# A change to a kernel

A Trainium2 kernel in raw Bass for eight cores. Each change is traced through the code before it is run; then its result is given, and at the end why.

## The inputs

From the reference program:

~~~python
kernel_name = 'mk_adj_resnorm_d1_adj_r2_ba96ea'
_drawn_inputs = setup_inputs
def setup_inputs(seed: int=0):
    np.random.seed(seed)
    _w = jnp.asarray
    def _rec_inputs():
        import jax
        import jax.numpy as jnp
        _gk = jax.random.key(seed)
        x = 7.22e-05 + 1 * jax.random.normal(jax.random.fold_in(_gk, 1), (128, 64, 512), jnp.float32)
        _a = jax.random.bernoulli(jax.random.fold_in(_gk, 2), 0.0625, (64, 64))
        _a = jnp.logical_or(_a, jnp.eye(64, dtype=bool))
        _af = _a.astype(jnp.float32)
        adj = _af
        return (x, adj)
    x, adj = _rec_inputs()
    def _L0_gnn_setup():
        import jax, jax.numpy as jnp
        import numpy as np
        EPS = 1e-08
        def _row_stochastic_causal(A, causal_mask):
            A = A * causal_mask
            deg = jnp.maximum(A.sum(axis=-1, keepdims=True), EPS)
            return A / deg
        key = jax.random.key(seed)
        k = jax.random.split(key, 5)
        B, N, D = (4, 1024, 512)
        s = 1.0 / np.sqrt(D)
        h = jax.random.normal(k[0], (B, N, D), dtype=jnp.float32)
        W_lang = jax.random.normal(k[1], (D, D), dtype=jnp.float32) * s
        W_grav = jax.random.normal(k[2], (D, D), dtype=jnp.float32) * s
        W_V = jax.random.normal(k[3], (D, D), dtype=jnp.float32) * s
        W_O = jax.random.normal(k[4], (D, D), dtype=jnp.float32) * s
        causal_mask = jnp.tril(jnp.ones((N, N), dtype=jnp.float32))
        gate_logit = jnp.zeros((), jnp.float32)
        log_sigma = jnp.zeros((), jnp.float32)
        return {'h': h, 'causal_mask': causal_mask, 'W_lang': W_lang, 'W_grav': W_grav, 'W_V': W_V, 'W_O': W_O, 'gate_logit': gate_logit, 'log_sigma': log_sigma}
    _L0_gnn_all = _L0_gnn_setup()
    _L0_gnn_in = {k: v for k, v in _L0_gnn_all.items() if k in ('W_lang', 'W_grav', 'W_V', 'W_O', 'gate_logit', 'log_sigma')}
    del _L0_gnn_all
    return {'x': x, 'adj': adj, 'L0_gnn_W_lang': _L0_gnn_in['W_lang'], 'L0_gnn_W_grav': _L0_gnn_in['W_grav'], 'L0_gnn_W_V': _L0_gnn_in['W_V'], 'L0_gnn_W_O': _L0_gnn_in['W_O'], 'L0_gnn_gate_logit': _L0_gnn_in['gate_logit'], 'L0_gnn_log_sigma': _L0_gnn_in['log_sigma']}
def setup_inputs(seed=0):
    import zlib
    import numpy as np
    out = dict(_drawn_inputs(seed))
    spreads = {}
    factors = {}
    for name, (base, spread) in spreads.items():
        noise = np.random.default_rng([zlib.crc32(name.encode()), seed]).standard_normal(out[name].shape)
        drawn = base * np.exp(spread * noise) if base else spread * noise
        out[name] = jnp.asarray(drawn.astype(out[name].dtype))
    for name, factor in factors.items():
        out[name] = (out[name] * factor).astype(out[name].dtype)
    return out
~~~

## The kernel

This version passes the check below.

~~~python
from contextlib import ExitStack
import numpy as np
import concourse.bass as bass
from concourse import mybir
from concourse.alu_op_type import AluOpType as ALU
ACT = mybir.ActivationFunctionType
F32 = mybir.dt.float32
F32R = mybir.dt.float32r
AX_X = mybir.AxisListType.X
NCORES = 8
P = 128
EPS_DEG = 1e-8
EPS_LN = 1e-5
LANG, GRAV, VAL, OUT = range(4)
def adj_resnorm(nc, x, xT, wT_lang, wT_grav, w_v, wT_o, adj, gate_logit, log_sigma, out):
    GRAPHS, N, D = x.shape
    DC = D // P
    TILES = 4
    ROWS = TILES * P
    GROUPS = GRAPHS * N // ROWS
    HALF = D // 2
    LATE = GROUPS * TILES - 2
    HALVES = (slice(0, HALF), slice(HALF, D))
    RING = 4
    assert P == 2 * N and ROWS == D == 512 and GROUPS == 2 and DC == TILES
    order = [("z", g, w, j) for g in range(GROUPS) for w in (LANG, GRAV) for j in range(DC)]
    order += [("c", i) for i in range(DC)]
    order += [("v", 0, 0), ("v", 0, 1), ("out", 0, 0), ("v", 0, 2), ("out", 0, 1), ("v", 0, 3), ("out", 0, 2),
              ("v", 1, 0), ("out", 0, 3), ("v", 1, 1), ("out", 1, 0), ("v", 1, 2), ("out", 1, 1),
              ("v", 1, 3, 0), ("out", 1, 2), ("v", 1, 3, 1), ("out", 1, 3, 0), ("out", 1, 3, 1)]
    LAST = (1, TILES - 1)
    JOB = {name: i for i, name in enumerate(order)}
    HI_COUNT = {name: i + 1 for i, name in enumerate([n for n in order if n[0] != "out"])}
    x_rows = x.rearrange("(g t a) n d -> g t (a n) d", t=TILES, a=2)
    out_rows = out.rearrange("(g t a) n d -> g t (a n) d", t=TILES, a=2)
    with ExitStack() as ctx:
        def sb(name, shape, dt=F32):
            return ctx.enter_context(nc.sbuf_tensor(name, shape, dt))
        def ps(name, shape):
            return ctx.enter_context(nc.psum_tensor(name, shape, F32))
        def sem(name):
            return ctx.enter_context(nc.semaphore(name))
        ring = [ps(f"ring{i}", [P, D]) for i in range(RING)]
        gram = ps("gram", [P, TILES, 2, P])
        cross_T = ps("cross_T", [P, TILES, P])
        aux = ps("aux", [P, TILES * P])
        kT_ps = aux[:, :].rearrange("p (t n) -> p t n", n=P)
        spread_ps = aux[:, :].rearrange("p (t w m) -> p t w m", w=2, m=N)
        SPARE = {("z", 0, GRAV, 0): aux[:, :], ("z", 0, GRAV, 1): cross_T[:, :, :].rearrange("p t n -> p (t n)")}
        assert all(RING <= JOB[name] < RING + len(SPARE) for name in SPARE)
        stage = [sb(f"stage{i}", [P, DC, D]) for i in range(4)]
        W_SLOT, XT_SLOT, ROWS_SLOT = (0, 2, 0, 1), (1, 3), (2, 3)
        rows = [stage[s] for s in ROWS_SLOT]
        w_hi = [sb(f"w_hi{i}", [P, DC, D], F32R) for i in range(4)]
        w_lo = [sb(f"w_lo{i}", [P, DC, D], F32R) for i in range(4)]
        hT_hi = [sb(f"hT_hi{i}", [P, DC, ROWS], F32R) for i in range(GROUPS)]
        hT_lo = [sb(f"hT_lo{i}", [P, DC, ROWS], F32R) for i in range(GROUPS)]
        zT = [sb(f"zT{i}", [P, DC, 2, ROWS], F32R) for i in range(2)]
        c_hi, c_lo = w_hi[LANG], w_lo[LANG]
        v_hi, v_lo = w_hi[GRAV], w_lo[GRAV]
        zeros = sb("zeros", [P, 2 * P], F32R)
        ident = sb("ident", [P, P])
        ident_r = sb("ident_r", [P, P], F32R)
        ident_own = sb("ident_own", [P, N])
        adj_own = sb("adj_own", [P, N])
        not_eye = sb("not_eye", [P, N])
        mask = sb("mask", [P, N])
        same_graph = sb("same_graph", [P, P], F32R)
        scal = sb("scal", [P, 9])
        exponent_scale = sb("exponent_scale", [P, TILES])
        w_pair = sb("w_pair", [P, TILES, 2])
        minus_half = sb("minus_half", [P, TILES])
        plus_half = sb("plus_half", [P, TILES])
        ln_eps = sb("ln_eps", [P, 1])
        table_probe = sb("table_probe", [P, 1])
        cross = sb("cross", [P, TILES, 2, N], F32R)
        half_sym = sb("half_sym", [P, TILES, 2, N])
        sym = sb("sym", [P, TILES, 2, N])
        diag = sb("diag", [P, TILES, 2, N])
        lang0 = sb("lang0", [P, TILES, N])
        dist = sb("dist", [P, TILES, N])
        expd = sb("expd", [P, TILES, N])
        att = sb("att", [P, TILES, 2, N])
        att_s = sb("att_s", [P, TILES, 2, N])
        norm2 = sb("norm2", [P, TILES, 2])
        cols = sb("cols", [P, TILES, 2])
        cols_r = sb("cols_r", [P, 2, TILES, 2], F32R)
        cols_d = sb("cols_d", [P, 2, TILES, 2, N], F32R)
        clamped = sb("clamped", [P, TILES])
        exp_bias = sb("exp_bias", [P, TILES])
        rowsum = sb("rowsum", [P, TILES, 2])
        norm = sb("norm", [P, TILES])
        least_sum = sb("least_sum", [P, TILES, 2])
        deg = sb("deg", [P, TILES, 2])
        deg_r = sb("deg_r", [P, TILES, 2])
        factor = sb("factor", [P, TILES, 2])
        k_own = sb("k_own", [P, TILES, N])
        k_split = sb("k_split", [P, TILES, 2, N], F32R)
        kT_hi = sb("kT_hi", [P, TILES, P], F32R)
        kT_lo = sb("kT_lo", [P, TILES, P], F32R)
        stats = sb("stats", [P, GROUPS * TILES, 2, 6])
        moments = sb("moments", [P, GROUPS * TILES, 2])
        var_eps = sb("var_eps", [P, GROUPS * TILES])
        minus_mean = sb("minus_mean", [P, GROUPS * TILES])
        rstd = sb("rstd", [P, GROUPS * TILES])
        shift = sb("shift", [P, GROUPS * TILES])
        stage_loaded = [[sem(f"stage_loaded{i}_{c}") for c in range(DC)] for i in range(4)]
        first_loaded = [sem(f"first_loaded{h}") for h in range(2)]
        first_hi_ready = sem("first_hi_ready")
        rows_loaded = [sem(f"rows_loaded{g}") for g in range(GROUPS)]
        small_loaded = sem("small_loaded")
        out_stored = sem("out_stored")
        w_hi_ready = [sem(f"w_hi_ready{i}") for i in range(4)]
        w_lo_ready = [sem(f"w_lo_ready{i}") for i in range(4)]
        h_hi_ready = [sem(f"h_hi_ready{g}") for g in range(GROUPS)]
        h_lo_ready = [sem(f"h_lo_ready{g}") for g in range(GROUPS)]
        zeros_ready = sem("zeros_ready")
        consts = sem("consts")
        table_ready = sem("table_ready")
        own_ready = sem("own_ready")
        mask_ready = sem("mask_ready")
        scalars = sem("scalars")
        sigma_exp = sem("sigma_exp")
        ring_filled = sem("ring_filled")
        hi_written = sem("hi_written")
        ring_drained = sem("ring_drained")
        gram_filled = sem("gram_filled")
        cross_copied = sem("cross_copied")
        gram_read = sem("gram_read")
        cross_transposed = sem("cross_transposed")
        sym_ready = sem("sym_ready")
        lang0_ready = sem("lang0_ready")
        diag_ready = sem("diag_ready")
        cols_r_ready = sem("cols_r_ready")
        cols_d_ready = sem("cols_d_ready")
        clamp_ready = sem("clamp_ready")
        cols_ready = sem("cols_ready")
        norm_ready = sem("norm_ready")
        spread_filled = sem("spread_filled")
        lang_ready = sem("lang_ready")
        dist_ready = sem("dist_ready")
        exp_ready = sem("exp_ready")
        grav_ready = sem("grav_ready")
        sums_ready = sem("sums_ready")
        factor_ready = sem("factor_ready")
        scaled_ready = sem("scaled_ready")
        k_ready = sem("k_ready")
        k_hi_ready = sem("k_hi_ready")
        k_lo_ready = sem("k_lo_ready")
        kT_filled = sem("kT_filled")
        kT_hi_ready = sem("kT_hi_ready")
        kT_lo_ready = sem("kT_lo_ready")
        stats_ready = sem("stats_ready")
        moments_ready = sem("moments_ready")
        var_ready = sem("var_ready")
        minus_mean_ready = sem("minus_mean_ready")
        rstd_ready = sem("rstd_ready")
        shift_ready = sem("shift_ready")
        last_but_one_ready = sem("last_but_one_ready")
        last_ready = sem("last_ready")
        out_ready = [sem(f"out_ready{g}") for g in range(GROUPS)]
        def slot_of(job):
            return job if job < RING else job - len(SPARE)
        def job_in(slot):
            return slot if slot < RING else slot + len(SPARE)
        def bank(name):
            b = SPARE[name] if name in SPARE else ring[slot_of(JOB[name]) % RING]
            return b[:, 0:HALF] if name[0] in ("v", "out") and len(name) == 4 else b[:, :]
        def columns_of(name):
            return slice(name[3] * HALF, (name[3] + 1) * HALF) if len(name) == 4 else slice(0, D)
        def own(a, graph, *index):
            return a[(slice(graph * N, (graph + 1) * N), *index, slice(graph * N, (graph + 1) * N))]
        def over_tiles(a):
            return a[:, :].rearrange("p (t m) -> p t m", t=1).to_broadcast([P, TILES, N])
        def ident_over_tiles():
            return ident_own[:, :].rearrange("p (t m) -> p t m", t=1).to_broadcast([P, 2 * TILES, N])
        def per_row(a):
            return a.rearrange("p t (w m) -> p (t w) m", m=1).to_broadcast([P, 2 * TILES, N])
        def flat(a):
            return a.rearrange("p t w m -> p (t w) m")
        block = ctx.enter_context(nc.Block())
        @block.sync
        def _(sp):
            def load(slot, c, src):
                sp.dma_start(stage[slot][:, c, :], src).then_inc(stage_loaded[slot][c], 16)
            for c in range(DC):
                load(XT_SLOT[0], c, xT[0, c])
                if c > 0:
                    load(W_SLOT[LANG], c, wT_lang[c])
            for c in range(DC):
                load(W_SLOT[GRAV], c, wT_grav[c])
            for c in range(DC):
                load(XT_SLOT[1], c, xT[1, c])
            sp.wait_ge(w_lo_ready[LANG], DC)
            for c in range(DC):
                load(W_SLOT[VAL], c, w_v[c])
            sp.wait_ge(h_lo_ready[0], DC)
            for c in range(DC):
                load(W_SLOT[OUT], c, wT_o[c])
            sp.wait_ge(w_lo_ready[GRAV], DC)
            sp.dma_start(rows[0][:, :, :], x_rows[0].rearrange("t p d -> p t d")).then_inc(rows_loaded[0], 16)
            for a in range(2):
                sp.dma_start(adj_own[a * N:(a + 1) * N, :], adj).then_inc(small_loaded, 16)
            sp.dma_start(scal[:, 0:1], gate_logit.partition_broadcast(P)).then_inc(small_loaded, 16)
            sp.dma_start(scal[:, 1:2], log_sigma.partition_broadcast(P)).then_inc(small_loaded, 16)
            sp.wait_ge(h_lo_ready[1], DC)
            sp.dma_start(rows[1][:, 0:LAST[1], :],
                         x_rows[1, 0:LAST[1]].rearrange("t p d -> p t d")).then_inc(rows_loaded[1], 16)
            for g in range(GROUPS):
                for t in range(TILES):
                    if (g, t) == LAST:
                        continue
                    if g * TILES + t == LATE:
                        sp.wait_ge(last_but_one_ready, 1)
                    else:
                        sp.wait_ge(out_ready[g], t + 1)
                    sp.dma_start(out_rows[g, t], rows[g][:, t, :]).then_inc(out_stored, 16)
            g, t = LAST
            for half, cols_ in enumerate(HALVES):
                sp.wait_ge(last_ready, half + 1)
                sp.dma_start(out_rows[g, t][:, cols_], rows[g][:, t, cols_]).then_inc(out_stored, 16)
            sp.wait_ge(out_stored, 16 * (GROUPS * TILES + 1))
        @block.gpsimd
        def _(pool):
            pool.memset(ident[:, :], 0.0).then_inc(consts, 1)
            pool.memset(same_graph[:, :].bitcast(F32), 0.0).then_inc(consts, 1)
            pool.memset(minus_half[:, :], -0.5).then_inc(consts, 1)
            pool.memset(plus_half[:, :], 0.5).then_inc(consts, 1)
            pool.memset(ln_eps[:, :], EPS_LN).then_inc(consts, 1)
            pool.memset(least_sum[:, :, :], EPS_DEG).then_inc(consts, 1)
            pool.memset(kT_hi[:, :, :].bitcast(F32), 0.0).then_inc(consts, 1)
            pool.memset(kT_lo[:, :, :].bitcast(F32), 0.0).then_inc(consts, 1)
            pool.wait_ge(consts, 8)
            pool.affine_select(out=ident[:, :], in_=ident[:, :], compare_op=ALU.not_equal, fill=1.0,
                               base=0, pattern=[[-1, P]], channel_multiplier=1).then_inc(consts, 1)
            pool.wait_ge(own_ready, 4)
            pool.tensor_scalar(not_eye[:, :], ident_own[:, :], -1.0, 1.0, ALU.mult, ALU.add).then_inc(consts, 1)
            pool.wait_ge(consts, 10)
            pool.wait_ge(small_loaded, 64)
            pool.tensor_tensor(mask[:, :], adj_own[:, :], not_eye[:, :], ALU.mult).then_inc(mask_ready, 1)
            pool.wait_ge(scalars, 8)
            def norms(g):
                pool.wait_ge(diag_ready, g * 2 + 2)
                pool.tensor_tensor(exp_bias[:, :], norm2[:, :, GRAV], exponent_scale[:, :],
                                   ALU.mult).then_inc(cols_ready, 1)
                pool.tensor_scalar(clamped[:, :], norm2[:, :, LANG], EPS_DEG * EPS_DEG, None,
                                   ALU.max).then_inc(clamp_ready, 1)
                pool.tensor_copy(cols[:, :, GRAV], norm2[:, :, GRAV]).then_inc(cols_ready, 1)
                pool.wait_ge(clamp_ready, g + 1)
                pool.tensor_tensor(cols[:, :, LANG], clamped[:, :], minus_half[:, :],
                                   ALU.pow).then_inc(cols_ready, 1)
                pool.tensor_tensor(norm[:, :], clamped[:, :], plus_half[:, :], ALU.pow).then_inc(norm_ready, 1)
                pool.wait_ge(norm_ready, g * 2 + 1)
                pool.tensor_tensor(least_sum[:, :, LANG], norm[:, :], least_sum[:, :, GRAV],
                                   ALU.mult).then_inc(norm_ready, 1)
            norms(0)
            norms(1)
            for i in range(GROUPS * TILES):
                pool.wait_ge(moments_ready, i + 1)
                pool.tensor_tensor(var_eps[:, i:i + 1], moments[:, i, 1:2], ln_eps[:, :], ALU.add).then_inc(var_ready, 1)
                pool.wait_ge(var_ready, i + 1)
                pool.tensor_tensor(rstd[:, i:i + 1], var_eps[:, i:i + 1], minus_half[:, 0:1],
                                   ALU.pow).then_inc(rstd_ready, 1)
                if i < LATE:
                    pool.tensor_scalar(minus_mean[:, i:i + 1], moments[:, i, 0:1], -1.0, None,
                                       ALU.mult).then_inc(minus_mean_ready, 1)
                    pool.wait_ge(rstd_ready, i + 1)
                    pool.wait_ge(minus_mean_ready, i + 1)
                    pool.tensor_tensor(shift[:, i:i + 1], minus_mean[:, i:i + 1], rstd[:, i:i + 1],
                                       ALU.mult).then_inc(shift_ready, 1)
        @block.tensor
        def _(pe):
            def take(name):
                if JOB[name] >= RING and name not in SPARE:
                    pe.wait_ge(ring_drained, job_in(slot_of(JOB[name]) - RING) + 1)
            def split3(psum, pairs):
                n = 0
                for a_hi, a_lo, b_hi, b_lo in pairs:
                    for a, b in ((a_hi, b_hi), (a_hi, b_lo), (a_lo, b_hi)):
                        n += 1
                        last = pe.matmul(psum, a, b, start=(n == 1), stop=(n == 3 * len(pairs)))
                return last
            def warm_up(n):
                pe.wait_ge(zeros_ready, 1)
                for _ in range(n):
                    pe.matmul(gram[:, 0, :, :], zeros[:, 0:P], zeros[:, :], start=True, stop=True)
            def z_first():
                w, g = LANG, 0
                operands = ((w_hi, hT_hi), (w_hi, hT_lo), (w_lo, hT_hi))
                for c in range(DC - 1):
                    for n, (a, b) in enumerate(operands):
                        if (c, n) == (0, 0):
                            pe.wait_ge(first_hi_ready, 1)
                        else:
                            pe.wait_ge((w_hi_ready[w], h_lo_ready[g], w_lo_ready[w])[n], c + 1)
                        if n == 0:
                            pe.wait_ge(h_hi_ready[g], c + 1)
                        for j in range(DC):
                            if (c, n, j) == (0, 0, DC // 2):
                                pe.wait_ge(w_hi_ready[w], 1)
                            pe.matmul(bank(("z", g, w, j)), a[w][:, c, j * P:(j + 1) * P], b[g][:, c, :],
                                      start=(c == 0 and n == 0), stop=False)
                c = DC - 1
                pe.wait_ge(w_lo_ready[w], DC)
                pe.wait_ge(h_lo_ready[g], DC)
                for j in range(DC):
                    for n, (a, b) in enumerate(operands):
                        last = pe.matmul(bank(("z", g, w, j)), a[w][:, c, j * P:(j + 1) * P], b[g][:, c, :],
                                         start=False, stop=(n == 2))
                    last.then_inc(ring_filled, 1)
            def z_job(g, w, j):
                if j == 0:
                    pe.wait_ge(w_lo_ready[w], DC)
                    pe.wait_ge(h_lo_ready[g], DC)
                name = ("z", g, w, j)
                take(name)
                part = slice(j * P, (j + 1) * P)
                split3(bank(name), [(w_hi[w][:, c, part], w_lo[w][:, c, part], hT_hi[g][:, c, :], hT_lo[g][:, c, :])
                                    for c in range(DC)]).then_inc(ring_filled, 1)
            def c_job(i):
                if i == 0:
                    pe.wait_ge(w_lo_ready[VAL], DC)
                    pe.wait_ge(w_lo_ready[OUT], DC)
                name = ("c", i)
                take(name)
                part = slice(i * P, (i + 1) * P)
                split3(bank(name), [(w_hi[VAL][:, e, part], w_lo[VAL][:, e, part], w_hi[OUT][:, e, :],
                                     w_lo[OUT][:, e, :]) for e in range(DC)]).then_inc(ring_filled, 1)
            def v_job(name):
                _, g, t = name[:3]
                tile, cols_ = slice(t * P, (t + 1) * P), columns_of(name)
                take(name)
                for c in range(DC):
                    if JOB[name] == JOB["v", 0, 0]:
                        pe.wait_ge(ring_drained, JOB["c", c] + 1)
                    for n, (a, b) in enumerate(((hT_hi, c_hi), (hT_hi, c_lo), (hT_lo, c_hi))):
                        last = pe.matmul(bank(name), a[g][:, c, tile], b[:, c, cols_],
                                         start=(c == 0 and n == 0), stop=(c == DC - 1 and n == 2))
                last.then_inc(ring_filled, 1)
            def residual(name):
                _, g, t = name[:3]
                tile = slice(t * P, (t + 1) * P)
                take(name)
                cols_ = columns_of(name)
                first = cols_.start // P
                for i in range((cols_.stop - cols_.start) // P):
                    for n, a in enumerate((hT_hi, hT_lo)):
                        pe.matmul(bank(name)[:, i * P:(i + 1) * P], a[g][:, first + i, tile], ident_r[:, :],
                                  start=(i == 0 and n == 0), stop=False, skip_group_check=True)
            def out_job(name):
                _, g, t = name[:3]
                seeded = (g, t) == LAST
                cols_ = columns_of(name)
                if t == 0:
                    pe.wait_ge(kT_hi_ready, g * 2 + 2)
                    pe.wait_ge(kT_lo_ready, g * 2 + 2)
                if not seeded:
                    take(name)
                v_name = ("v",) + name[1:]
                pe.wait_ge(hi_written, HI_COUNT[v_name])
                for n, (a, b) in enumerate(((kT_hi, v_hi), (kT_lo, v_hi), (kT_hi, v_lo))):
                    if n == 2:
                        pe.wait_ge(ring_drained, JOB[v_name] + 1)
                    last = pe.matmul(bank(name), a[:, t, :], b[:, t, cols_], start=(n == 0 and not seeded),
                                     stop=(n == 2), skip_group_check=seeded)
                last.then_inc(ring_filled, 1)
            def grams(g, w):
                pe.wait_ge(ring_drained, JOB["z", g, w, DC - 1] + 1)
                if (g, w) != (0, LANG):
                    pe.wait_ge(gram_read, (g * 2 + w) * 2)
                for t in range(TILES):
                    tile = slice(t * P, (t + 1) * P)
                    for c in range(DC):
                        last = pe.matmul(gram[:, t, :, :], zT[w][:, c, 0, tile], zT[w][:, c, :, tile],
                                         start=(t % 2 == 0 and c == 0), stop=False, skip_group_check=True)
                    if t % 2 == 1:
                        last.then_inc(gram_filled, 1)
            def cross_transposes(g):
                if g == 0:
                    pe.wait_ge(own_ready, 5)
                pe.wait_ge(cross_copied, g * 4 + 4)
                for t in range(TILES):
                    last = pe.matmul(cross_T[:, t, :], cross[:, t, :, :].rearrange("p w m -> p (w m)"), ident_r[:, :],
                                     start=True, stop=True)
                last.then_inc(cross_transposed, 1)
            def spread(g):
                pe.wait_ge(cols_d_ready, g * 2 + 2)
                if g > 0:
                    pe.wait_ge(kT_lo_ready, g * 2)
                for part in range(2):
                    last = pe.matmul(aux[:, :], same_graph[:, :], cols_d[:, part].rearrange("p t w m -> p (t w m)"),
                                     start=(part == 0), stop=(part == 1))
                last.then_inc(spread_filled, 1)
            def k_transposes(g):
                pe.wait_ge(k_hi_ready, g + 1)
                pe.wait_ge(k_lo_ready, g + 1)
                for t in range(TILES):
                    last = pe.matmul(kT_ps[:, t, :], k_split[:, t, :, :].rearrange("p h m -> p (h m)"), ident_r[:, :],
                                     start=True, stop=True)
                last.then_inc(kT_filled, 1)
            warm_up(16)
            z_first()
            z_job(0, GRAV, 0)
            grams(0, LANG)
            z_job(0, GRAV, 1)
            z_job(0, GRAV, 2)
            z_job(0, GRAV, 3)
            z_job(1, LANG, 0)
            grams(0, GRAV)
            z_job(1, LANG, 1)
            cross_transposes(0)
            z_job(1, LANG, 2)
            z_job(1, LANG, 3)
            z_job(1, GRAV, 0)
            grams(1, LANG)
            spread(0)
            z_job(1, GRAV, 1)
            z_job(1, GRAV, 2)
            z_job(1, GRAV, 3)
            c_job(0)
            grams(1, GRAV)
            c_job(1)
            cross_transposes(1)
            k_transposes(0)
            c_job(2)
            c_job(3)
            v_job(("v", 0, 0))
            v_job(("v", 0, 1))
            spread(1)
            out_job(("out", 0, 0))
            v_job(("v", 0, 2))
            out_job(("out", 0, 1))
            v_job(("v", 0, 3))
            out_job(("out", 0, 2))
            v_job(("v", 1, 0))
            out_job(("out", 0, 3))
            k_transposes(1)
            v_job(("v", 1, 1))
            out_job(("out", 1, 0))
            v_job(("v", 1, 2))
            out_job(("out", 1, 1))
            v_job(("v", 1, 3, 0))
            out_job(("out", 1, 2))
            v_job(("v", 1, 3, 1))
            residual(("out", 1, 3, 0))
            residual(("out", 1, 3, 1))
            out_job(("out", 1, 3, 0))
            out_job(("out", 1, 3, 1))
        @block.scalar
        def _(act):
            def w_part(w, c):
                again = w != GRAV and not (w == VAL and c == 0)
                act.wait_ge(stage_loaded[W_SLOT[w]][c], 32 if again else 16)
                act.activation(w_hi[w][:, c, :], stage[W_SLOT[w]][:, c, :], ACT.Copy).then_inc(w_hi_ready[w], 1)
            def h_part(g, c):
                act.wait_ge(stage_loaded[XT_SLOT[g]][c], 16)
                act.activation(hT_hi[g][:, c, :], stage[XT_SLOT[g]][:, c, :], ACT.Copy).then_inc(h_hi_ready[g], 1)
            def hi(name, dst):
                act.wait_ge(ring_filled, JOB[name] + 1)
                act.activation(dst, bank(name), ACT.Copy).then_inc(hi_written, 1)
            def z_part(g, w, j):
                hi(("z", g, w, j), zT[w][:, j, 0, :])
            def c_part(i):
                hi(("c", i), c_hi[:, i, :])
            def v_part(name):
                hi(name, v_hi[:, name[2], columns_of(name)])
            def cross_copies(g, w):
                act.wait_ge(gram_filled, (g * 2 + w) * 2 + 2)
                for a in range(2):
                    act.activation(cross[a * N:(a + 1) * N, :, w, :], own(gram, a, slice(0, TILES), 1),
                                   ACT.Copy).then_inc(cross_copied, 1)
            def exps(g):
                act.wait_ge(cols_ready, g * 3 + 3)
                act.wait_ge(dist_ready, g + 1)
                for t in range(TILES):
                    act.activation(expd[:, t, :], dist[:, t, :], ACT.Exp, bias=exp_bias[:, t:t + 1],
                                   scale=scal[:, 7:8]).then_inc(exp_ready, 1)
            def k_part(g):
                act.wait_ge(k_ready, g + 1)
                act.activation(k_split[:, :, 0, :], k_own[:, :, :], ACT.Copy).then_inc(k_hi_ready, 1)
            def kT_part(g):
                act.wait_ge(kT_filled, g + 1)
                for part, (kT, ready) in enumerate(((kT_hi, kT_hi_ready), (kT_lo, kT_lo_ready))):
                    for a in range(2):
                        act.activation(own(kT, a, slice(0, TILES)),
                                       kT_ps[part * N:(part + 1) * N, :, a * N:(a + 1) * N],
                                       ACT.Copy).then_inc(ready, 1)
            def normalise(g, t):
                i = g * TILES + t
                act.wait_ge(shift_ready, i + 1)
                act.activation(rows[g][:, t, :], rows[g][:, t, :], ACT.Identity, bias=shift[:, i:i + 1],
                               scale=rstd[:, i:i + 1]).then_inc(out_ready[g], 1)
            for half, cols_ in enumerate(HALVES):
                act.dma_start(stage[W_SLOT[LANG]][:, 0, cols_], wT_lang[0][:, cols_]).then_inc(first_loaded[half], 16)
            act.wait_ge(zeros_ready, 1)
            act.activation(table_probe[:, :], zeros[:, 0:1].bitcast(F32), ACT.Copy).then_inc(table_ready, 1)
            for c in range(DC):
                h_part(0, c)
            for c in range(DC):
                w_part(GRAV, c)
            for j in range(DC):
                z_part(0, LANG, j)
            h_part(1, 0)
            h_part(1, 1)
            z_part(0, GRAV, 0)
            h_part(1, 2)
            h_part(1, 3)
            cross_copies(0, LANG)
            w_part(VAL, 0)
            w_part(VAL, 1)
            z_part(0, GRAV, 1)
            w_part(VAL, 2)
            w_part(VAL, 3)
            z_part(0, GRAV, 2)
            w_part(OUT, 0)
            w_part(OUT, 1)
            z_part(0, GRAV, 3)
            w_part(OUT, 2)
            w_part(OUT, 3)
            z_part(1, LANG, 0)
            cross_copies(0, GRAV)
            act.wait_ge(small_loaded, 64)
            act.activation(scal[:, 2:3], scal[:, 0:1], ACT.Exp, scale=-1.0).then_inc(sigma_exp, 1)
            act.activation(scal[:, 3:4], scal[:, 1:2], ACT.Exp).then_inc(sigma_exp, 1)
            z_part(1, LANG, 1)
            z_part(1, LANG, 2)
            z_part(1, LANG, 3)
            z_part(1, GRAV, 0)
            cross_copies(1, LANG)
            exps(0)
            z_part(1, GRAV, 1)
            z_part(1, GRAV, 2)
            k_part(0)
            z_part(1, GRAV, 3)
            c_part(0)
            cross_copies(1, GRAV)
            c_part(1)
            kT_part(0)
            c_part(2)
            c_part(3)
            v_part(("v", 0, 0))
            v_part(("v", 0, 1))
            exps(1)
            v_part(("v", 0, 2))
            k_part(1)
            v_part(("v", 0, 3))
            v_part(("v", 1, 0))
            kT_part(1)
            v_part(("v", 1, 1))
            normalise(0, 0)
            v_part(("v", 1, 2))
            normalise(0, 1)
            normalise(0, 2)
            v_part(("v", 1, 3, 0))
            normalise(0, 3)
            v_part(("v", 1, 3, 1))
            normalise(1, 0)
            normalise(1, 1)
        @block.vector
        def _(dve):
            def gate_and_sigma():
                dve.wait_ge(sigma_exp, 2)
                dve.tensor_scalar(scal[:, 4:5], scal[:, 2:3], 1.0, None, ALU.add).then_inc(scalars, 1)
                dve.tensor_tensor(scal[:, 6:7], scal[:, 3:4], scal[:, 3:4], ALU.mult).then_inc(scalars, 1)
                dve.wait_ge(scalars, 2)
                dve.reciprocal(scal[:, 5:6], scal[:, 4:5]).then_inc(scalars, 1)
                dve.reciprocal(scal[:, 8:9], scal[:, 6:7]).then_inc(scalars, 1)
                dve.wait_ge(scalars, 4)
                dve.tensor_scalar(scal[:, 7:8], scal[:, 8:9], -0.5, None, ALU.mult).then_inc(scalars, 1)
                dve.tensor_copy(w_pair[:, :, 0], scal[:, 5:6].to_broadcast([P, TILES])).then_inc(scalars, 1)
                dve.wait_ge(scalars, 6)
                dve.tensor_scalar(w_pair[:, :, 1], w_pair[:, :, 0], -1.0, 1.0, ALU.mult, ALU.add).then_inc(scalars, 1)
                dve.wait_ge(scalars, 7)
                dve.tensor_copy(exponent_scale[:, :], scal[:, 7:8].to_broadcast([P, TILES])).then_inc(scalars, 1)
            def lo(name, dst, hi_part):
                dve.wait_ge(hi_written, HI_COUNT[name])
                dve.tensor_tensor(dst, bank(name), hi_part.bitcast(F32), ALU.subtract).then_inc(ring_drained, 1)
            def w_part(w, c):
                dve.wait_ge(w_hi_ready[w], c + 1)
                dve.tensor_tensor(w_lo[w][:, c, :], stage[W_SLOT[w]][:, c, :], w_hi[w][:, c, :].bitcast(F32),
                                  ALU.subtract).then_inc(w_lo_ready[w], 1)
            def h_part(g, c):
                dve.wait_ge(h_hi_ready[g], c + 1)
                dve.tensor_tensor(hT_lo[g][:, c, :], stage[XT_SLOT[g]][:, c, :], hT_hi[g][:, c, :].bitcast(F32),
                                  ALU.subtract).then_inc(h_lo_ready[g], 1)
            def z_part(g, w, j):
                lo(("z", g, w, j), zT[w][:, j, 1, :], zT[w][:, j, 0, :])
            def c_part(i):
                lo(("c", i), c_lo[:, i, :], c_hi[:, i, :])
            def v_part(name):
                t, cols_ = name[2], columns_of(name)
                lo(name, v_lo[:, t, cols_], v_hi[:, t, cols_])
            def half_symmetric(g, w):
                dve.wait_ge(cross_copied, (g * 2 + w) * 2 + 2)
                for a in range(2):
                    dve.tensor_tensor(half_sym[a * N:(a + 1) * N, :, w, :], own(gram, a, slice(0, TILES), 0),
                                      cross[a * N:(a + 1) * N, :, w, :].bitcast(F32),
                                      ALU.add).then_inc(gram_read, 1)
            def symmetric(g):
                dve.wait_ge(gram_read, g * 4 + 4)
                dve.wait_ge(cross_transposed, g + 1)
                for w in (LANG, GRAV):
                    for a in range(2):
                        rows_a = slice(a * N, (a + 1) * N)
                        dve.tensor_tensor(sym[rows_a, :, w, :], cross_T[w * N:(w + 1) * N, :, rows_a],
                                          half_sym[rows_a, :, w, :], ALU.add).then_inc(sym_ready, 1)
                dve.wait_ge(sym_ready, g * 4 + 4)
            def cosines(g):
                if g == 0:
                    dve.wait_ge(mask_ready, 1)
                dve.scalar_tensor_tensor(out=lang0[:, :, :], in0=sym[:, :, LANG, :], scalar=0.0,
                                         in1=over_tiles(mask), op0=ALU.max, op1=ALU.mult).then_inc(lang0_ready, 1)
            def squared_norms(g):
                dve.tensor_tensor(flat(diag[:, :, :, :]), flat(sym[:, :, :, :]), ident_over_tiles(),
                                  ALU.mult).then_inc(diag_ready, 1)
                dve.wait_ge(diag_ready, g * 2 + 1)
                dve.tensor_reduce(norm2[:, :, :], diag[:, :, :, :], AX_X, ALU.add).then_inc(diag_ready, 1)
            def columns(g):
                dve.wait_ge(cols_ready, g * 3 + 3)
                dve.tensor_copy(cols_r[:, 0], cols[:, :, :]).then_inc(cols_r_ready, 1)
                dve.wait_ge(cols_r_ready, g * 2 + 1)
                dve.tensor_tensor(cols_r[:, 1], cols[:, :, :], cols_r[:, 0].bitcast(F32),
                                  ALU.subtract).then_inc(cols_r_ready, 1)
                dve.wait_ge(cols_r_ready, g * 2 + 2)
                for part in range(2):
                    dve.tensor_tensor(flat(cols_d[:, part]), ident_over_tiles(), per_row(cols_r[:, part].bitcast(F32)),
                                      ALU.mult).then_inc(cols_d_ready, 1)
            def distances(g):
                dve.wait_ge(spread_filled, g + 1)
                dve.scalar_tensor_tensor(out=dist[:, :, :], in0=sym[:, :, GRAV, :], scalar=-2.0,
                                         in1=spread_ps[:, :, GRAV, :], op0=ALU.mult,
                                         op1=ALU.add).then_inc(dist_ready, 1)
                dve.wait_ge(lang0_ready, g + 1)
                dve.tensor_tensor(att[:, :, LANG, :], lang0[:, :, :], spread_ps[:, :, LANG, :],
                                  ALU.mult).then_inc(lang_ready, 1)
            def gravity(g):
                dve.wait_ge(exp_ready, g * TILES + TILES)
                dve.scalar_tensor_tensor(out=att[:, :, GRAV, :], in0=expd[:, :, :], scalar=1.0,
                                         in1=over_tiles(mask), op0=ALU.min, op1=ALU.mult).then_inc(grav_ready, 1)
                dve.wait_ge(grav_ready, g + 1)
                dve.wait_ge(lang_ready, g + 1)
                dve.tensor_reduce(rowsum[:, :, :], att[:, :, :, :], AX_X, ALU.add).then_inc(sums_ready, 1)
                dve.wait_ge(norm_ready, g * 2 + 2)
                dve.wait_ge(sums_ready, g * 2 + 1)
                dve.tensor_tensor(deg[:, :, :], rowsum[:, :, :], least_sum[:, :, :], ALU.max).then_inc(sums_ready, 1)
                dve.wait_ge(sums_ready, g * 2 + 2)
                dve.reciprocal(deg_r[:, :, :], deg[:, :, :]).then_inc(factor_ready, 1)
                dve.wait_ge(factor_ready, g * 2 + 1)
                dve.tensor_tensor(factor[:, :, :], deg_r[:, :, :], w_pair[:, :, :],
                                  ALU.mult).then_inc(factor_ready, 1)
            def combine(g):
                dve.wait_ge(factor_ready, g * 2 + 2)
                dve.tensor_tensor(flat(att_s[:, :, :, :]), flat(att[:, :, :, :]), per_row(factor[:, :, :]),
                                  ALU.mult).then_inc(scaled_ready, 1)
                dve.wait_ge(scaled_ready, g + 1)
                dve.tensor_tensor(k_own[:, :, :], att_s[:, :, LANG, :], att_s[:, :, GRAV, :],
                                  ALU.add).then_inc(k_ready, 1)
            def k_part(g):
                dve.wait_ge(k_hi_ready, g + 1)
                dve.tensor_tensor(k_split[:, :, 1, :], k_own[:, :, :], k_split[:, :, 0, :].bitcast(F32),
                                  ALU.subtract).then_inc(k_lo_ready, 1)
            def residual(g, t):
                if t == 0:
                    dve.wait_ge(rows_loaded[g], 16)
                name = ("out", g, t)
                dve.wait_ge(ring_filled, JOB[name] + 1)
                dve.tensor_tensor(rows[g][:, t, :], bank(name), rows[g][:, t, :], ALU.add).then_inc(ring_drained, 1)
            def statistics(g, t):
                dve.wait_ge(ring_drained, JOB["out", g, t] + 1)
                dve.bn_stats(stats[:, g * TILES + t, 0, :], rows[g][:, t, :]).then_inc(stats_ready, 1)
            def half_statistics(half):
                name = ("out", *LAST, half)
                dve.wait_ge(ring_filled, JOB[name] + 1)
                dve.bn_stats(stats[:, GROUPS * TILES - 1, half, :], bank(name)).then_inc(stats_ready, 1)
            def aggregate(g, t):
                i = g * TILES + t
                halves = 2 if (g, t) == LAST else 1
                dve.wait_ge(stats_ready, i + halves)
                dve.bn_aggr(moments[:, i, :],
                            stats[:, i, 0:halves, :].rearrange("p h s -> p (h s)")).then_inc(moments_ready, 1)
            def normalise(g, t):
                i = g * TILES + t
                dve.wait_ge(rstd_ready, i + 1)
                dve.tensor_scalar(rows[g][:, t, :], rows[g][:, t, :], moments[:, i, 0:1], rstd[:, i:i + 1],
                                  ALU.subtract, ALU.mult).then_inc(last_but_one_ready, 1)
            def normalise_half(half):
                name = ("out", *LAST, half)
                g, t = LAST
                i = g * TILES + t
                dve.wait_ge(rstd_ready, i + 1)
                dve.tensor_scalar(rows[g][:, t, columns_of(name)], bank(name), moments[:, i, 0:1], rstd[:, i:i + 1],
                                  ALU.subtract, ALU.mult).then_inc(last_ready, 1)
            dve.memset(zeros[:, :].bitcast(F32), 0.0).then_inc(zeros_ready, 1)
            for c in range(DC):
                if c == 0:
                    for half, ready in enumerate((first_hi_ready, w_hi_ready[LANG])):
                        dve.wait_ge(first_loaded[half], 16)
                        dve.tensor_copy(w_hi[LANG][:, 0, HALVES[half]],
                                        stage[W_SLOT[LANG]][:, 0, HALVES[half]]).then_inc(ready, 1)
                else:
                    dve.wait_ge(stage_loaded[W_SLOT[LANG]][c], 16)
                    dve.tensor_copy(w_hi[LANG][:, c, :], stage[W_SLOT[LANG]][:, c, :]).then_inc(w_hi_ready[LANG], 1)
                h_part(0, c)
                w_part(LANG, c)
            dve.wait_ge(consts, 9)
            for a in range(2):
                dve.memset(own(same_graph, a).bitcast(F32), 1.0).then_inc(own_ready, 1)
                dve.tensor_copy(ident_own[a * N:(a + 1) * N, :], own(ident, a)).then_inc(own_ready, 1)
            dve.tensor_copy(ident_r[:, :], ident[:, :]).then_inc(own_ready, 1)
            for c in range(DC):
                w_part(GRAV, c)
            for j in range(DC):
                z_part(0, LANG, j)
            h_part(1, 0)
            h_part(1, 1)
            z_part(0, GRAV, 0)
            h_part(1, 2)
            h_part(1, 3)
            w_part(VAL, 0)
            w_part(VAL, 1)
            z_part(0, GRAV, 1)
            half_symmetric(0, LANG)
            w_part(VAL, 2)
            w_part(VAL, 3)
            z_part(0, GRAV, 2)
            w_part(OUT, 0)
            w_part(OUT, 1)
            z_part(0, GRAV, 3)
            w_part(OUT, 2)
            w_part(OUT, 3)
            z_part(1, LANG, 0)
            half_symmetric(0, GRAV)
            z_part(1, LANG, 1)
            gate_and_sigma()
            symmetric(0)
            squared_norms(0)
            cosines(0)
            z_part(1, LANG, 2)
            z_part(1, LANG, 3)
            columns(0)
            z_part(1, GRAV, 0)
            half_symmetric(1, LANG)
            distances(0)
            z_part(1, GRAV, 1)
            gravity(0)
            combine(0)
            z_part(1, GRAV, 2)
            k_part(0)
            z_part(1, GRAV, 3)
            c_part(0)
            half_symmetric(1, GRAV)
            c_part(1)
            symmetric(1)
            squared_norms(1)
            cosines(1)
            c_part(2)
            c_part(3)
            columns(1)
            v_part(("v", 0, 0))
            v_part(("v", 0, 1))
            distances(1)
            residual(0, 0)
            gravity(1)
            v_part(("v", 0, 2))
            combine(1)
            residual(0, 1)
            v_part(("v", 0, 3))
            k_part(1)
            statistics(0, 0)
            residual(0, 2)
            aggregate(0, 0)
            statistics(0, 1)
            v_part(("v", 1, 0))
            aggregate(0, 1)
            residual(0, 3)
            statistics(0, 2)
            statistics(0, 3)
            v_part(("v", 1, 1))
            aggregate(0, 2)
            aggregate(0, 3)
            residual(1, 0)
            statistics(1, 0)
            v_part(("v", 1, 2))
            aggregate(1, 0)
            residual(1, 1)
            statistics(1, 1)
            v_part(("v", 1, 3, 0))
            aggregate(1, 1)
            residual(1, 2)
            statistics(1, 2)
            v_part(("v", 1, 3, 1))
            aggregate(1, 2)
            half_statistics(0)
            half_statistics(1)
            aggregate(1, 3)
            normalise(1, 2)
            normalise_half(0)
            normalise_half(1)
def build_program(shapes):
    nc = bass.Bass("TRN2", target_bir_lowering=False)
    args = [nc.dram_tensor(name, shape, F32, kind="ExternalInput").ap() for name, shape in shapes.items()]
    out = nc.dram_tensor("out", shapes["x"], F32, kind="ExternalOutput").ap()
    adj_resnorm(nc, *args, out)
    return nc
def kernel(x, adj, L0_gnn_W_lang, L0_gnn_W_grav, L0_gnn_W_V, L0_gnn_W_O, L0_gnn_gate_logit, L0_gnn_log_sigma):
    from concourse.bass_utils import run_bass_kernel_spmd
    x = np.asarray(x)
    graphs, n, d = x.shape
    rows_per_group = d
    groups = graphs * n // (NCORES * rows_per_group)
    chunks = d // P
    def chunked(w):
        return np.ascontiguousarray(np.asarray(w).reshape(chunks, P, d))
    def transposed(w):
        return chunked(np.asarray(w).T)
    shared = {
        "wT_lang": transposed(L0_gnn_W_lang),
        "wT_grav": transposed(L0_gnn_W_grav),
        "w_v": chunked(L0_gnn_W_V),
        "wT_o": transposed(L0_gnn_W_O),
        "adj": np.ascontiguousarray(np.asarray(adj)),
        "gate_logit": np.asarray(L0_gnn_gate_logit).reshape(1),
        "log_sigma": np.asarray(L0_gnn_log_sigma).reshape(1),
    }
    x_cores = x.reshape(NCORES, graphs // NCORES, n, d)
    xT_cores = x.reshape(NCORES, groups, rows_per_group, chunks, P).transpose(0, 1, 3, 4, 2)
    in_maps = [{"x": np.ascontiguousarray(x_cores[c]), "xT": np.ascontiguousarray(xT_cores[c]), **shared}
               for c in range(NCORES)]
    nc = build_program({name: a.shape for name, a in in_maps[0].items()})
    res = run_bass_kernel_spmd(nc, in_maps, core_ids=list(range(NCORES)))
    return np.concatenate([res.results[c]["out"] for c in range(NCORES)], axis=0)
~~~

## The check

Each version is built for the chip and then run in the instruction-level simulator with its race detector on. The run must end, and the outputs must be finite and agree with the reference within bounds. A version can fail by a data race, a semaphore race, a deadlock, NaN or inf, wrong values, a read of memory that it has not written, or a refusal by the build. The simulator fills memory that was never written with NaN and refuses most reads of bytes that still belong to an earlier tile. The race detector takes semaphore waits and drains, with what follows from them, as order. Queue order serves between TensorE's matmuls and transposes, except in the row-tile case below; on another engine it does not order a compute instruction's write after an earlier compute instruction's read, whatever the distance. It also counts as data races, when nothing orders them, two engines on one PSUM bank and 32-partition quadrant, reads included; two matmuls from different row tiles of one tiling mode into one bank and quadrant; and two Pool instructions in which different Q7 cores both read or both write the same 16 partitions, the cores being counted from each operand's start partition. A wait on an engine's compute instruction covers its earlier compute instructions. Most reads of SBUF or PSUM bytes last written under another tensor's name are refused, padding included.

## Change 1, to the kernel above

~~~diff
--- before.py
+++ after.py
@@ -105,8 +105,10 @@
         rstd = sb("rstd", [P, GROUPS * TILES])
         shift = sb("shift", [P, GROUPS * TILES])
         stage_loaded = [[sem(f"stage_loaded{i}_{c}") for c in range(DC)] for i in range(4)]
-        first_loaded = [sem(f"first_loaded{h}") for h in range(2)]
-        first_hi_ready = sem("first_hi_ready")
+        first_w_loaded = [sem(f"first_w_loaded{h}") for h in range(2)]
+        first_h_loaded = [sem(f"first_h_loaded{h}") for h in range(2)]
+        first_w_hi_ready = sem("first_w_hi_ready")
+        first_h_hi_ready = sem("first_h_hi_ready")
         rows_loaded = [sem(f"rows_loaded{g}") for g in range(GROUPS)]
         small_loaded = sem("small_loaded")
         out_stored = sem("out_stored")
@@ -183,10 +185,12 @@
         def _(sp):
             def load(slot, c, src):
                 sp.dma_start(stage[slot][:, c, :], src).then_inc(stage_loaded[slot][c], 16)
-            for c in range(DC):
+            for half, cols_ in enumerate(HALVES):
+                sp.dma_start(stage[XT_SLOT[0]][:, 0, cols_], xT[0, 0][:, cols_]).then_inc(first_h_loaded[half], 16)
+            load(XT_SLOT[0], 1, xT[0, 1])
+            for c in range(2, DC):
                 load(XT_SLOT[0], c, xT[0, c])
-                if c > 0:
-                    load(W_SLOT[LANG], c, wT_lang[c])
+                load(W_SLOT[LANG], c, wT_lang[c])
             for c in range(DC):
                 load(W_SLOT[GRAV], c, wT_grav[c])
             for c in range(DC):
@@ -287,26 +291,36 @@
             def z_first():
                 w, g = LANG, 0
                 operands = ((w_hi, hT_hi), (w_hi, hT_lo), (w_lo, hT_hi))
+                def product(c, n, j, cols_=slice(0, D), start=False):
+                    a, b = operands[n]
+                    pe.matmul(bank(("z", g, w, j))[:, cols_], a[w][:, c, j * P:(j + 1) * P], b[g][:, c, cols_],
+                              start=start, stop=False, skip_group_check=j < DC // 2)
+                pe.wait_ge(first_w_hi_ready, 1)
+                pe.wait_ge(first_h_hi_ready, 1)
+                for j in range(DC // 2):
+                    product(0, 0, j, HALVES[0], start=True)
+                pe.wait_ge(h_hi_ready[g], 1)
+                for j in range(DC // 2):
+                    product(0, 0, j, HALVES[1])
+                pe.wait_ge(w_hi_ready[w], 1)
+                for j in range(DC // 2, DC):
+                    product(0, 0, j, start=True)
                 for c in range(DC - 1):
-                    for n, (a, b) in enumerate(operands):
+                    for n in range(len(operands)):
                         if (c, n) == (0, 0):
-                            pe.wait_ge(first_hi_ready, 1)
-                        else:
-                            pe.wait_ge((w_hi_ready[w], h_lo_ready[g], w_lo_ready[w])[n], c + 1)
+                            continue
+                        pe.wait_ge((w_hi_ready[w], h_lo_ready[g], w_lo_ready[w])[n], c + 1)
                         if n == 0:
                             pe.wait_ge(h_hi_ready[g], c + 1)
                         for j in range(DC):
-                            if (c, n, j) == (0, 0, DC // 2):
-                                pe.wait_ge(w_hi_ready[w], 1)
-                            pe.matmul(bank(("z", g, w, j)), a[w][:, c, j * P:(j + 1) * P], b[g][:, c, :],
-                                      start=(c == 0 and n == 0), stop=False)
+                            product(c, n, j)
                 c = DC - 1
                 pe.wait_ge(w_lo_ready[w], DC)
                 pe.wait_ge(h_lo_ready[g], DC)
                 for j in range(DC):
                     for n, (a, b) in enumerate(operands):
                         last = pe.matmul(bank(("z", g, w, j)), a[w][:, c, j * P:(j + 1) * P], b[g][:, c, :],
-                                         start=False, stop=(n == 2))
+                                         start=False, stop=(n == 2), skip_group_check=j < DC // 2)
                     last.then_inc(ring_filled, 1)
             def z_job(g, w, j):
                 if j == 0:
@@ -398,7 +412,7 @@
                     last = pe.matmul(kT_ps[:, t, :], k_split[:, t, :, :].rearrange("p h m -> p (h m)"), ident_r[:, :],
                                      start=True, stop=True)
                 last.then_inc(kT_filled, 1)
-            warm_up(16)
+            warm_up(18)
             z_first()
             z_job(0, GRAV, 0)
             grams(0, LANG)
@@ -491,10 +505,15 @@
                 act.activation(rows[g][:, t, :], rows[g][:, t, :], ACT.Identity, bias=shift[:, i:i + 1],
                                scale=rstd[:, i:i + 1]).then_inc(out_ready[g], 1)
             for half, cols_ in enumerate(HALVES):
-                act.dma_start(stage[W_SLOT[LANG]][:, 0, cols_], wT_lang[0][:, cols_]).then_inc(first_loaded[half], 16)
+                act.dma_start(stage[W_SLOT[LANG]][:, 0, cols_], wT_lang[0][:, cols_]).then_inc(first_w_loaded[half], 16)
+            act.dma_start(stage[W_SLOT[LANG]][:, 1, :], wT_lang[1]).then_inc(stage_loaded[W_SLOT[LANG]][1], 16)
             act.wait_ge(zeros_ready, 1)
             act.activation(table_probe[:, :], zeros[:, 0:1].bitcast(F32), ACT.Copy).then_inc(table_ready, 1)
-            for c in range(DC):
+            for half, ready in enumerate((first_h_hi_ready, h_hi_ready[0])):
+                act.wait_ge(first_h_loaded[half], 16)
+                act.activation(hT_hi[0][:, 0, HALVES[half]], stage[XT_SLOT[0]][:, 0, HALVES[half]],
+                               ACT.Copy).then_inc(ready, 1)
+            for c in range(1, DC):
                 h_part(0, c)
             for c in range(DC):
                 w_part(GRAV, c)
@@ -580,6 +599,8 @@
                 dve.tensor_tensor(w_lo[w][:, c, :], stage[W_SLOT[w]][:, c, :], w_hi[w][:, c, :].bitcast(F32),
                                   ALU.subtract).then_inc(w_lo_ready[w], 1)
             def h_part(g, c):
+                if (g, c) == (0, 0):
+                    dve.wait_ge(first_h_hi_ready, 1)
                 dve.wait_ge(h_hi_ready[g], c + 1)
                 dve.tensor_tensor(hT_lo[g][:, c, :], stage[XT_SLOT[g]][:, c, :], hT_hi[g][:, c, :].bitcast(F32),
                                   ALU.subtract).then_inc(h_lo_ready[g], 1)
@@ -693,8 +714,8 @@
             dve.memset(zeros[:, :].bitcast(F32), 0.0).then_inc(zeros_ready, 1)
             for c in range(DC):
                 if c == 0:
-                    for half, ready in enumerate((first_hi_ready, w_hi_ready[LANG])):
-                        dve.wait_ge(first_loaded[half], 16)
+                    for half, ready in enumerate((first_w_hi_ready, w_hi_ready[LANG])):
+                        dve.wait_ge(first_w_loaded[half], 16)
                         dve.tensor_copy(w_hi[LANG][:, 0, HALVES[half]],
                                         stage[W_SLOT[LANG]][:, 0, HALVES[half]]).then_inc(ready, 1)
                 else:
~~~

### Trace

1. The hunks in order.
   - Semaphores: `first_loaded` and `first_hi_ready` become `first_w_loaded[2]`, `first_h_loaded[2]`, `first_w_hi_ready` and `first_h_hi_ready`.
   - SP block: `xT[0, 0]` is loaded into `stage[1][:, 0, :]` as two halves, each incrementing `first_h_loaded[half]`. `xT[0, 1]` is loaded alone, then chunks 2 and 3 of `xT` and `wT_lang`.
   - `z_first`: chunk 0's hi*hi product is split by column half for j = 0, 1 in ring banks 0 and 1. The later products go through `product`, and `skip_group_check` is set for j < 2.
   - `warm_up(16)` becomes `warm_up(18)`.
   - ACT block: it issues `wT_lang[1]` into `stage[0][:, 1, :]`. `h_part(0, 0)` is replaced by two half activations.
   - DVE: `h_part` gains a wait on `first_h_hi_ready`, and the `first_w_*` names are substituted.

2. Semaphore names. Net two more semaphores are allocated. Counting the list gives 16 for `stage_loaded` and under 100 in total. The old names `first_loaded` and `first_hi_ready` were used in the ACT DMA loop, in `z_first` and in the DVE opening loop. All three are rewritten, so no dangling name remains.

3. SP loads. Is every chunk of `xT[0]` and `wT_lang` still loaded once?
   - `xT[0]`: chunk 0 in halves 0:256 and 256:512, chunk 1 alone, chunks 2 and 3 in `range(2, DC)`.
   - `wT_lang`: chunk 0 by ACT in halves, chunk 1 by ACT with `stage_loaded[0][1]` += 16, chunks 2 and 3 by SP.
   Coverage is complete. The counts do change, however: `stage_loaded[1][0]` is no longer incremented by the first load of slot 1, chunk 0. Its waiters have to be listed, which step 8 does.

4. Half products in `z_first`. PE waits `first_w_hi_ready` >= 1 and `first_h_hi_ready` >= 1, then runs `product(0, 0, j, HALVES[0], start=True)` for j = 0, 1.
   - The stationary columns are 0:128 and 128:256, inside DVE's first half copy of `w_hi[LANG][:, 0, 0:256]`. The moving columns are 0:256, inside ACT's first half activation.
   - Then `h_hi_ready[0]` >= 1 releases columns 256:512 with `start=False`.
   - Is the second half added to stale PSUM? On the Trainium skill's PSUM page, the first matmul with `first_mm` clears the written bits of the whole 2 KiB bank on the quadrants it writes. M is 128, so all four quadrants are cleared.
   - Columns 256:512 therefore have clear bits and are overwritten. Each bank holds one job, so no other group is open there. This closes on `start=True` covering the whole bank.

5. The remaining products.
   - For j = 2, 3, `pe.wait_ge(w_hi_ready[w], 1)` precedes full-width `start=True` products. Columns 256:512 of `w_hi` are written by DVE's second half copy, which carries that increment. Both halves of `hT_hi` are covered by the earlier waits.
   - Loop trip (0, 0) is skipped. Trip (0, 1) waits `h_lo_ready[0]` >= 1 and trip (0, 2) waits `w_lo_ready[LANG]` >= 1. Trip (1, 0) waits `w_hi_ready` >= 2 and `h_hi_ready` >= 2, and trip (2, 2) waits `w_lo_ready` >= 3.
   - `product` passes `stop=False`; the last chunk stops at n == 2 for each j.
   - The split groups carry `skip_group_check` on every matmul of j = 0, 1, the final ones included. The count of products per bank is still 12 full-width equivalents.

6. ACT and DVE opening.
   - The first half activation increments `first_h_hi_ready`, and the second increments `h_hi_ready[0]` to 1. `h_part(0, 1)` to `h_part(0, 3)` then raise it to 4, the same totals as before.
   - `h_part(0, c)` for c = 1 to 3 waits `stage_loaded[1][c]` >= 16, which SP's loads of those chunks supply.
   - Does DVE read `stage[1][:, 0, :]` before both halves land? Its `h_part(0, 0)` waits `first_h_hi_ready` and `h_hi_ready[0]` >= 1. Both activations follow their waits on `first_h_loaded`, so the two loads are ordered before the subtraction.
   - DVE's copy of LANG chunk 1 waits `stage_loaded[0][1]` >= 16, now met by ACT's DMA. The VAL load of that chunk is issued only after `sp.wait_ge(w_lo_ready[LANG], DC)`, so 16 has one source there and VAL's 32 remains reachable.
   - `warm_up(18)` adds two writes of zeros to `gram` on the same PE queue before `grams(0, LANG)` restarts that bank. This is harmless.

7. VAL's use of slot 0. `w_part(VAL, 0)` has `again` false and waits 16. LANG chunk 0 still uses private semaphores, so `stage_loaded[0][0]` reaches 16. Chunks 1 to 3 wait 32: LANG gives 16 and VAL gives 16. Closed.

8. OUT's use of slot 1. `W_SLOT` is (0, 2, 0, 1), so OUT uses slot 1, the slot of `XT_SLOT[0]`. The line, untouched by the diff, is `again = w != GRAV and not (w == VAL and c == 0)`, followed by `act.wait_ge(stage_loaded[W_SLOT[w]][c], 32 if again else 16)`.
   - For w = OUT, c = 0, `again` is true, so ACT waits `stage_loaded[1][0]` >= 32.
   - Before the change the increments were `load(1, 0, xT[0, 0])`, 16, and `load(1, 0, wT_o[0])`, 16: total 32.
   - After it, `xT[0, 0]` increments only `first_h_loaded[0]` and `first_h_loaded[1]`. The only increment left is `load(W_SLOT[OUT], 0, wT_o[0])`, giving 16.
   - Does another line add to it? `rows` loads use slots 2 and 3 and increment `rows_loaded`. ACT's new DMA increments `stage_loaded[0][1]`. The GRAV and `xT[1]` loads use slots 2 and 3. Nothing else touches `stage_loaded[1][0]`, so it ends at 16.
   - For chunks 1 to 3 of OUT, the `xT` loads still go through `load(XT_SLOT[0], c, ...)`, so 32 is reached there. Chunk 0 alone is short.

9. Consequences of the short count. ACT's queue is in order, and it stops at `w_part(OUT, 0)`, after `z_part(0, GRAV, 2)`.
   - `w_hi_ready[OUT]` stays 0, so DVE's `w_part(OUT, 0)` stops as well.
   - `z_part(0, GRAV, 3)` never runs, so `hi_written` and `ring_drained` stop growing and PE stops in `take` or in `grams(0, GRAV)`.
   - SP waits for ever on `out_ready[0]` >= 1. The wait fails on every schedule.

10. Ranking. Steps 4 to 7 show no earlier race, stale read or wrong operand before ACT reaches that wait. The certain fault is the unreachable value 32 on `stage_loaded[1][0]`. The forecast is a run that never ends: ACT is stuck waiting for OUT chunk 0, and the other engines stall behind it.

Verdict before the run: it deadlocks (chance of passing: 2 in 100).

### Result

The version deadlocked.

~~~text
DeadlockException: Deadlock detected!
simulate(): machine quiescent with 5 timeline(s) still parked — deadlock:
  Core 0: ACT is stuck at I-839 (EventSemaphore, just before kernel.py:468): stage_loaded1_0 (Sem104) is 16 and must be >= 32. Everything found on this core that adds to it has run; SP I-67 (DMACopy, kernel.py:187) is the last in program order.
  Core 0: PE is stuck at I-363 (EventSemaphore, just before kernel.py:388): ring_drained (Sem147) is 7 and must be >= 8. DVE I-1023 (TensorTensor, kernel.py:596) would add 1, but comes 5 instructions after I-1018, where DVE is stuck; 28 more instructions would add to it.
  Core 0: SP is stuck at I-79 (EventSemaphore, just before kernel.py:221): out_ready0 (Sem182) is 0 and must be >= 1. ACT I-924 (Activation, kernel.py:505) would add 1, but comes 85 instructions after I-839, where ACT is stuck; 3 more instructions would add to it.
  Core 0: PL is stuck at I-117 (EventSemaphore, just before kernel.py:248): scalars (Sem143) is 0 and must be >= 8. DVE I-1036 (TensorScalarPtr, kernel.py:582) would add 1, but comes 18 instructions after I-1018, where DVE is stuck; 7 more instructions would add to it.
  Core 0: DVE is stuck at I-1018 (EventSemaphore, just before kernel.py:599): w_hi_ready3 (Sem129) is 0 and must be >= 1. ACT I-840 (Activation, kernel.py:468) would add 1, but comes 1 instruction after I-839, where ACT is stuck; 3 more instructions would add to it.
~~~

## Trying a fix

Step 8 found it: ACT at I-839 finds `stage_loaded1_0` at 16 and needs 32, because `xT[0, 0]` now counts only on `first_h_loaded`. The wait for OUT chunk 0 must ask for 16. No other printed wait on `stage_loaded` has the slip.

~~~diff
--- before.py
+++ after.py
@@ -464,5 +464,5 @@
         def _(act):
             def w_part(w, c):
-                again = w != GRAV and not (w == VAL and c == 0)
+                again = w != GRAV and c > 0
                 act.wait_ge(stage_loaded[W_SLOT[w]][c], 32 if again else 16)
                 act.activation(w_hi[w][:, c, :], stage[W_SLOT[w]][:, c, :], ACT.Copy).then_inc(w_hi_ready[w], 1)
~~~

ACT converts only GRAV, VAL and OUT; chunk 0 of each now has one counted load, chunks 1 to 3 of VAL and OUT still have two. `wT_o[0]` alone can supply the 16, and SP issues it after `h_lo_ready[0]` reaches 4, which follows both half activations and DVE's read of slot 1. The remaining risk is a hidden fault in the split groups of banks 0 and 1, where `start=True` names only half the columns; the bank-wide clear should cover it. Chance of passing: 93 in 100.

The patched version passed the check.

The run confirms that ACT no longer stops at `w_part(OUT, 0)` and that the split groups agree with the reference; the patched version was not run on a chip. The patch cures the fault: 16 on that semaphore now means that `wT_o[0]` has landed. It gives up neither an overlap nor a part of the change. Another place to mend was the second half load of `xT[0, 0]`, counted on `stage_loaded[1][0]` with ACT's wait for that half moved there.

## Why change 1 failed

The deciding rule comes from the code: a wait above the sum of all increments never passes. Before the change, the two loads of slot 1, chunk 0 both counted on one semaphore, so the value in `again`'s wait could be reached. A chip would hang as well, since the same instructions run there; this was not run.

The trace in hindsight. The forecast was right, and step 8 decided it.

Step 2 is false: "Net two more semaphores are allocated". Three semaphores (two in `first_loaded`, one in `first_hi_ready`) become six, so the net is three.

Step 1 is too wide in "The later products go through `product`": chunk 3's twelve products still call `pe.matmul` directly. The slip did not touch the forecast.

Step 9 left PE's stop open between `take` and `grams(0, GRAV)`. The result settles it: `take` for `("z", 1, LANG, 0)` needs only 3, while `grams(0, GRAV)` needs 8 and `ring_drained` is 7.

To carry over. When a load is moved to new semaphores, list every wait on the old semaphore, including later reuses of the same staging slot, and recompute the total each wait can still reach.
